# A change to a kernel

A Trainium2 kernel in Tile. Each change is traced through the code before it is run; then its result is given, and at the end why.

## The inputs

From the reference program:

~~~python
kernel_name = 'mk_adj_preln_d2_adj_512_4bbcff'
def setup_inputs(seed: int = 0):
    np.random.seed(seed)
    _w = jnp.asarray
    def _rec_inputs():
        import jax
        import jax.numpy as jnp
        _gk = jax.random.key(seed)
        x = -0.0003929 + 0.9999 * jax.random.normal(jax.random.fold_in(_gk, 1), (128, 128, 512), jnp.float32)
        _w = (1.0 + jnp.arange(128, dtype=jnp.float32)) ** -0.5
        _w = _w / _w.mean()
        _pij = jnp.clip(0.0625 * _w[:, None] * _w[None, :], 0.0, 1.0)
        _a = jax.random.uniform(jax.random.fold_in(_gk, 2), (128, 128)) < _pij
        _a = jnp.logical_or(_a, jnp.eye(128, dtype=bool))
        _af = _a.astype(jnp.float32)
        _af = _af * jax.random.uniform(jax.random.fold_in(_gk, 3), (128, 128), jnp.float32, 0.05, 1)
        adj = _af
        return x, adj
    x, adj = _rec_inputs()
    def _L0_gnn_setup():
        import jax, jax.numpy as jnp
        import numpy as np
        B, N, D, O = (8, 4096, 512, 512)
        key = jax.random.key(seed)
        k1, k2, k3, k4 = jax.random.split(key, 4)
        x = jax.random.normal(k1, (B, N, D), dtype=jnp.float32)
        adj = jax.random.uniform(k2, (N, N), dtype=jnp.float32)
        weight = jax.random.normal(k3, (D, O), dtype=jnp.float32) * 0.02
        bias = jax.random.normal(k4, (O,), dtype=jnp.float32) * 0.02
        return {'x': x, 'adj': adj, 'weight': weight, 'bias': bias}
    _L0_gnn_all = _L0_gnn_setup()
    _L0_gnn_in = {k: v for k, v in _L0_gnn_all.items() if k in ('weight', 'bias', )}
    del _L0_gnn_all
    def _L1_gnn_setup():
        import jax, jax.numpy as jnp
        import numpy as np
        B, N, D, H = (16, 1025, 512, 8)
        LN_EPS = 1e-05
        def _make_mask(key, n):
            n_proto = n - 1
            adj = jax.random.bernoulli(key, 0.03, (n_proto, n_proto)).astype(jnp.float32)
            adj = jnp.clip(adj + adj.T + jnp.eye(n_proto, dtype=jnp.float32), 0.0, 1.0)
            mask = jnp.zeros((n, n), dtype=jnp.float32)
            mask = mask.at[0, :].set(1.0).at[:, 0].set(1.0)
            mask = mask.at[1:, 1:].set(adj)
            return mask
        key = jax.random.key(seed)
        ks = jax.random.split(key, 7)
        s = 1.0 / np.sqrt(D)
        return {'x': jax.random.normal(ks[0], (B, N, D), dtype=jnp.float32), 'w_qkv': jax.random.uniform(ks[1], (D, 3 * D), dtype=jnp.float32, minval=-s, maxval=s), 'w_proj': jax.random.uniform(ks[2], (D, D), dtype=jnp.float32, minval=-s, maxval=s), 'b_proj': jnp.zeros((D,), dtype=jnp.float32), 'ln_gamma': jnp.ones((D,), dtype=jnp.float32), 'ln_beta': jnp.zeros((D,), dtype=jnp.float32), 'attn_mask': _make_mask(ks[3], N)}
    _L1_gnn_all = _L1_gnn_setup()
    _L1_gnn_in = {k: v for k, v in _L1_gnn_all.items() if k in ('w_qkv', 'w_proj', 'b_proj', 'ln_gamma', 'ln_beta', )}
    del _L1_gnn_all
    return {
        "x": x,
        "adj": adj,
        "L0_gnn_weight": _L0_gnn_in["weight"],
        "L0_gnn_bias": _L0_gnn_in["bias"],
        "L1_gnn_w_qkv": _L1_gnn_in["w_qkv"],
        "L1_gnn_w_proj": _L1_gnn_in["w_proj"],
        "L1_gnn_b_proj": _L1_gnn_in["b_proj"],
        "L1_gnn_ln_gamma": _L1_gnn_in["ln_gamma"],
        "L1_gnn_ln_beta": _L1_gnn_in["ln_beta"],
    }
~~~

## The kernel

This version passes the check below.

~~~python
import heapq
from contextlib import ExitStack
import concourse.bass as bass
import concourse.tile as tile
from concourse import mybir
from concourse.masks import make_identity
from concourse._compat import with_exitstack
F32 = mybir.dt.float32
AF = mybir.ActivationFunctionType
ALU = mybir.AluOpType
AX = mybir.AxisListType
P = 128
EPS = 1e-5
MASKED = 1e30
@with_exitstack
def kernel_body(
    ctx: ExitStack,
    tc: tile.TileContext,
    x: bass.AP,
    adj: bass.AP,
    w0: bass.AP,
    b0: bass.AP,
    w_qkv: bass.AP,
    w_proj: bass.AP,
    b_proj: bass.AP,
    gamma: bass.AP,
    beta: bass.AP,
    out: bass.AP,
):
    nc = tc.nc
    B, N, D = x.shape
    H = 8
    HD = D // H
    C = D // P
    G = 4
    Q, R = 4, 32
    F = D // 2
    assert N == P and HD * 2 == P and B % G == 0
    scale = HD ** -0.5
    const = ctx.enter_context(tc.tile_pool(name="const", bufs=1))
    work = ctx.enter_context(tc.tile_pool(name="work", bufs=2))
    stat = ctx.enter_context(tc.tile_pool(name="stat", bufs=8))
    dram = ctx.enter_context(tc.tile_pool(name="dram", bufs=3, space=bass.MemoryType.DRAM))
    psum = ctx.enter_context(tc.tile_pool(name="psum", bufs=1, space=bass.MemoryType.PSUM))
    ctx.enter_context(tc.manual_schedule())
    X, H0, YT, X1, X1D, H1, H1T, WQ, QKT, V, S, PT, OT, O, X1B, LEFT0, LEFT1, LEFT2 = ({} for _ in range(18))
    def load(i):
        X[i] = work.tile([P, D], F32, name="x", bufs=6)
        nc.sync.dma_start(out=X[i], in_=x[i])
    for i in range(2):
        load(i)
    adj_sb = const.tile([P, P], F32)
    nc.sync.dma_start(out=adj_sb, in_=adj)
    w0_sb = const.tile([P, 7, 2, F], F32)
    wp_sb = const.tile([P, 7, 2, F], F32)
    b0_b = const.tile([P, D], F32)
    bp_b = const.tile([P, D], F32)
    gamma_b = const.tile([P, D], F32)
    beta_b = const.tile([P, D], F32)
    def block(w, row, col):
        return w[row * F:(row + 1) * F, col:col + F].rearrange("(c p) o -> p c o", p=P)
    def load_square(w_sb, w):
        for k, row, col in ((0, 0, 0), (4, 0, F), (5, 1, 0), (3, 1, F)):
            nc.sync.dma_start(out=w_sb[:, k], in_=block(w, row, col))
    def broadcast(t, src):
        nc.sync.dma_start(out=t, in_=src.partition_broadcast(P))
    def combine(eng, b11, b12, b21, b22, t1, t2, t3, t4):
        eng.tensor_tensor(t1, b12, b11, op=ALU.subtract)
        eng.tensor_tensor(t2, b22, t1, op=ALU.subtract)
        eng.tensor_tensor(t3, b22, b12, op=ALU.subtract)
        eng.tensor_tensor(t4, b21, t2, op=ALU.subtract)
    def combine_square(eng, w):
        combine(eng, w[:, 0], w[:, 4], w[:, 5], w[:, 3], w[:, 1], w[:, 2], w[:, 4], w[:, 6])
    load_square(w0_sb, w0)
    for i in range(2, 4):
        load(i)
    broadcast(b0_b, b0)
    KINDS = range(3)
    def qkv_block(kind, row, col):
        return block(w_qkv, row, 2 * D + col * F if kind == 2 else col * D + kind * F)
    SUMS = {(kind, k): dram.tile([P, 2, F], F32, name=f"wt{kind}{k}", bufs=1) for kind in KINDS for k in (1, 2, 4, 6)}
    def combine_qkv(t, kind):
        bs, ts = ([work.tile([P, 2, 2, F], F32, name=n, bufs=1) for n in names] for names in (("sx", "pT"), ("s", "e")))
        bs, ts = ([t_[:, n] for t_ in ts_ for n in range(2)] for ts_ in (bs, ts))
        for n, b in enumerate(bs):
            nc.sync.dma_start(out=b, in_=qkv_block(kind, n // 2, n % 2))
        def sums():
            combine(nc.vector, *bs, *ts)
            for k, t_ in zip((1, 2, 4, 6), ts):
                nc.sync.dma_start(out=SUMS[kind, k], in_=t_)
        put(t, sums)
    def fetch(g, kind, k):
        t = WQ[g, kind, k] = work.tile([P, 2, F], F32, name="wq", bufs=5)
        plain = {0: (0, 0), 3: (1, 1), 5: (1, 0)}
        nc.sync.dma_start(out=t, in_=qkv_block(kind, *plain[k]) if k in plain else SUMS[kind, k])
    ident = const.tile([P, P], F32)
    make_identity(nc, ident)
    minus_half = const.tile([P, 1], F32)
    nc.vector.memset(minus_half, -0.5)
    adjT = const.tile([P, P], F32)
    maskb = const.tile([P, P], F32)
    def turn_adj():
        pa = psum.tile([P, P], F32, tag="at", name="pa", bufs=2)
        nc.tensor.transpose(pa, adj_sb, ident)
        nc.scalar.copy(adjT, pa)
    def make_mask():
        edge = const.tile([P, P], F32)
        some = const.tile([P, 1], F32)
        nc.vector.tensor_scalar(edge, adj_sb, 0.0, None, op0=ALU.not_equal)
        nc.vector.tensor_reduce(some, edge, AX.X, ALU.max)
        nc.vector.reciprocal(some, some)
        nc.vector.tensor_scalar(some, some, 0.0, None, op0=ALU.mult)
        nc.vector.tensor_scalar(edge, edge, 1.0, MASKED, op0=ALU.subtract, op1=ALU.mult)
        nc.vector.tensor_scalar(maskb, edge, some, None, op0=ALU.add)
    def stats_of(src):
        st = stat.tile([P, nc.vector.BN_STATS_DIM], F32, name="st")
        nc.vector.bn_stats(st, src)
        mv = stat.tile([P, nc.vector.BN_AGGR_DIM], F32, name="mv")
        nc.vector.bn_aggr(mv, st)
        ve = stat.tile([P, 1], F32, name="ve")
        nc.vector.tensor_scalar(ve, mv[:, 1:2], EPS, None, op0=ALU.add)
        rs = stat.tile([P, 1], F32, name="rs")
        nc.gpsimd.tensor_tensor(rs, ve, minus_half, op=ALU.pow)
        return mv[:, 0:1], rs
    def relu_norm(dst, src, mean, rs):
        shift = stat.tile([P, 1], F32, name="shift")
        nc.vector.tensor_scalar(shift, mean, rs, -1.0, op0=ALU.mult, op1=ALU.mult)
        nc.scalar.activation(dst, src, AF.Relu, bias=shift, scale=rs)
    def exchange(t, dst, src):
        w = src.shape[2]
        d = dram.tile([P, Q, w], F32, name=f"d{w}")
        nc.sync.dma_start(out=d, in_=src)
        put(t + 3, exchange_back, dst, d)
    def exchange_back(dst, d):
        for q in range(Q):
            nc.sync.dma_start(out=dst[q * R:(q + 1) * R, :, :],
                              in_=d[:, q, :].rearrange("(n r) w -> r n w", n=Q))
    def left_factors(t, gap, a11, a12, a21, a22, name):
        s1, s2, s3, s4 = (work.tile(list(a11.shape), F32, name=f"{name}{k}", bufs=1) for k in range(4))
        def combine(k, *a):
            put(t + k * gap, lambda: nc.gpsimd.tensor_tensor(*a[:3], op=a[3]))
        combine(0, s1, a21, a22, ALU.add)
        combine(1, s2, s1, a11, ALU.subtract)
        combine(2, s4, a12, s2, ALU.subtract)
        combine(3, s3, a11, a21, ALU.subtract)
        return a11, s1, s2, s4, s3, a12, a22
    PLAN = (("x", "start", 0), ("y", "start", 3), ("x", "start", 1), ("y", "add", 1), ("x", "add", 3),
            ("z", "add", 0), ("x", "start", 2))
    def seven(tags, product, start, results, after):
        banks = {}
        for k, (b, how, n) in enumerate(PLAN):
            t = yield
            first = k in (0, 1, 5)
            if first:
                banks[b] = psum.tile([P, 2, F], F32, tag=tags[b], name=f"p{tags[b]}", bufs=2 if b == "z" else 1)
            product(k, banks[b], first, k in (3, 5, 6))
            if how == "start":
                put(t + after, start, n, banks[b])
            else:
                put(t + after, add, results[n], banks[b])
    def add(c, p):
        nc.vector.tensor_tensor(c, p.rearrange("p a f -> p (a f)")[:, :c.shape[1]] if len(c.shape) == 2 else p, c,
                                op=ALU.add)
    def norm0(i, t):
        x_ = X[i]
        h0 = H0[i] = work.tile([P, D], F32, name="h0", bufs=2)
        mv, rs = stats_of(x_)
        put(t + 3.5, relu_norm, h0, x_, mv, rs)
        put(t + 5, lambda: nc.gpsimd.tensor_tensor(x_, x_, b0_b, op=ALU.add))
    def mix(i, t):
        p = psum.tile([P, C, P], F32, tag="at", name="pmix", bufs=2)
        for c in range(C):
            nc.tensor.matmul(p[:, c, :], lhsT=H0[i][:, c * P:(c + 1) * P], rhs=adjT, start=True, stop=True)
        del H0[i]
        if i % 2 == 0:
            YT[i // 2] = work.tile([P, C, 2, P], F32, name="yT")
        put(t + 1, nc.scalar.copy, YT[i // 2][:, :, i % 2, :], p)
    def pair_left(j, t, src, left, name):
        y = src.pop(j)
        left[j] = left_factors(t, 1.7, y[:, 0:2, 0, :], y[:, 2:4, 0, :], y[:, 0:2, 1, :], y[:, 2:4, 1, :], name)
    def pair_chain(left, w_sb, tiles, addend):
        def product(k, p, first, last):
            for c in range(2):
                nc.tensor.matmul(p[:, 0, :], lhsT=left[k][:, c, :], rhs=w_sb[:, k, c, :], start=first and c == 0,
                                 stop=last and c == 1, skip_group_check=True)
        results = [t[:, n * F:(n + 1) * F] for t in tiles for n in range(2)]
        def start(n, p):
            nc.vector.tensor_tensor(results[n], p[:, 0, :], addend[n // 2][:, n % 2 * F:(n % 2 + 1) * F], op=ALU.add)
        return seven({"x": "d0", "y": "d1", "z": "z"}, product, start, results, 1.0)
    def layer0(j):
        for b in (2 * j, 2 * j + 1):
            X1[b] = work.tile([P, D], F32, name="x1", bufs=3)
        return pair_chain(LEFT0.pop(j), w0_sb, (X1[2 * j], X1[2 * j + 1]), (X.pop(2 * j), X.pop(2 * j + 1)))
    def norm1(i, t):
        put(t + 3.5, norm1_out, i, t + 3.5, *stats_of(X1[i]))
    def norm1_out(i, t, mean, rs):
        h1 = work.tile([P, Q, C, R], F32, name="h1")
        relu_norm(h1.rearrange("p q c r -> p c q r"), X1[i].rearrange("p (c q r) -> p c q r", c=C, q=Q),
                  mean, rs)
        H1[i] = work.tile([P, Q, C * R], F32, name="h1x")
        exchange(t + 1.5, H1[i], h1.rearrange("p q c r -> p q (c r)"))
        nc.gpsimd.tensor_tensor(X1[i], X1[i], beta_b, op=ALU.add)
        X1D[i] = dram.tile([P, D], F32, name="x1d", bufs=16)
        nc.sync.dma_start(out=X1D[i], in_=X1.pop(i))
    def flip(i):
        g, j = divmod(i, G)
        if j == 0:
            H1T[g] = work.tile([P, C, G, P], F32, name="h1T")
        nc.vector.transpose(H1T[g][:, :, j, :].rearrange("p c (q r) -> p q c r", q=Q),
                            H1.pop(i).rearrange("p q (c r) -> p q c r", c=C))
    def group_left(g, t):
        h = H1T.pop(g)
        LEFT1[g] = left_factors(t, 2.8, h[:, 0:2, 0:2, :], h[:, 2:4, 0:2, :], h[:, 0:2, 2:4, :], h[:, 2:4, 2:4, :], "hsum")
    def qkv(g, kind):
        if kind == 0:
            QKT[g] = [work.tile([P, 2 * C, 2, P], F32, name="qkT", bufs=3) for _ in range(2)]
        if kind == 2:
            V[g] = [work.tile([P, 2, D], F32, name="v", bufs=3) for _ in range(2)]
            results = [t[:, :, n * F:(n + 1) * F] for t in V[g] for n in range(2)]
        else:
            results = [t[:, n * C + 2 * kind:n * C + 2 * kind + 2].rearrange("p m b n -> p m (b n)")
                       for t in QKT[g] for n in range(2)]
        def product(k, p, first, last):
            left, w = LEFT1[g][k], WQ.pop((g, kind, k))
            for half in range(2):
                for c in range(2):
                    if kind == 2:
                        lhsT, rhs = left[:, c, half, :], w[:, c, :]
                    else:
                        lhsT, rhs = w[:, c, half * P:(half + 1) * P], left[:, c].rearrange("p b n -> p (b n)")
                    nc.tensor.matmul(p[:, half, :], lhsT=lhsT, rhs=rhs, start=first and half == 0 and c == 0,
                                     stop=last and c == 1, skip_group_check=True)
        def start(n, p):
            nc.scalar.copy(results[n], p)
        odd = (3 * g + kind) % 2
        return seven({"x": f"c{odd}", "y": f"c{1 - odd}", "z": "z"}, product, start, results, 1.9)
    def scores(i, t):
        g, j = divmod(i, G)
        qk = QKT[g][j // 2]
        ps = [psum.tile([P, C, P], F32, tag="at", name=f"ps{e}", bufs=2) for e in range(2)]
        for c in range(C):
            for e in range(2):
                r = slice(e * HD, (e + 1) * HD)
                nc.tensor.matmul(ps[e][:, c, :], lhsT=qk[r, c, j % 2, :], rhs=qk[r, C + c, j % 2, :],
                                 start=True, stop=True)
        put(t + 1.2, softmax_mask, i, t + 1.2, ps)
    def softmax_mask(i, t, ps):
        s = work.tile([P, 2 * C, P], F32, name="s", bufs=1)
        m4 = maskb.unsqueeze(1).to_broadcast([P, C, P])
        for e in range(2):
            nc.vector.tensor_tensor(s[:, e * C:(e + 1) * C, :], ps[e], m4, op=ALU.add)
        mx = stat.tile([P, H], F32, name="mx")
        nc.vector.tensor_reduce(mx, s, AX.X, ALU.max)
        nc.vector.tensor_scalar(mx, mx, -scale, None, op0=ALU.mult)
        put(t + 3, softmax_exp, i, t + 3, s, mx)
    def softmax_exp(i, t, s, shift):
        e = work.tile([P, Q, H, R], F32, name="e", bufs=1)
        sm = stat.tile([P, H], F32, name="sm")
        def exps(heads):
            for h in heads:
                nc.scalar.activation(e[:, :, h, :], s[:, h, :].rearrange("p (q r) -> p q r", q=Q), AF.Exp,
                                     bias=shift[:, h:h + 1], scale=scale, accum_out=sm[:, h:h + 1])
        exps(range(H // 2))
        put(t + 2, exps, range(H // 2, H))
        put(t + 4.2, softmax_divide, i, t + 4.2, e, sm)
    def softmax_divide(i, t, e, sm):
        nc.vector.reciprocal(sm, sm)
        nc.gpsimd.tensor_tensor(e, e, sm.unsqueeze(1).unsqueeze(3).to_broadcast([P, Q, H, R]), op=ALU.mult)
        S[i] = work.tile([P, Q, H * R], F32, name="sx", bufs=1)
        exchange(t + 2, S[i], e.rearrange("p q h r -> p q (h r)"))
    def flip_probs(i):
        PT[i] = work.tile([P, 2 * C, P], F32, name="pT", bufs=1)
        nc.vector.transpose(PT[i].rearrange("p h (q r) -> p q h r", q=Q),
                            S.pop(i).rearrange("p q (h r) -> p q h r", h=H))
    def attend(i, t):
        v = V[i // G][i % G // 2][:, i % 2, :]
        p = psum.tile([P, C, P], F32, tag="at", name="po", bufs=2)
        for c in range(C):
            for e in range(2):
                h = (2 * c + e) * HD
                nc.tensor.matmul(p[e * HD:(e + 1) * HD, c, :], lhsT=v[:, h:h + HD],
                                 rhs=PT[i][:, e * C + c, :], start=True, stop=True)
        del PT[i]
        if i % 2 == 0:
            OT[i // 2] = work.tile([P, C, 2, P], F32, name="oT")
        put(t + 1.2, nc.scalar.copy, OT[i // 2][:, :, i % 2, :], p)
    def project(j):
        for b in (2 * j, 2 * j + 1):
            O[b] = work.tile([P, D], F32, name="o", bufs=3)
        return pair_chain(LEFT2.pop(j), wp_sb, (O[2 * j], O[2 * j + 1]), (bp_b, bp_b))
    def reload(i):
        X1B[i] = work.tile([P, D], F32, name="x1b", bufs=2)
        nc.sync.dma_start(out=X1B[i], in_=X1D.pop(i))
    def finish(i, t):
        o = O.pop(i)
        mean, rs = stats_of(o)
        t_ = work.tile([P, D], F32, name="t", bufs=2)
        nc.vector.scalar_tensor_tensor(t_, o, mean, gamma_b, op0=ALU.subtract, op1=ALU.mult)
        nc.gpsimd.tensor_tensor(o, o, X1B.pop(i), op=ALU.add)
        put(t + 6, finish_out, i, t_, rs, o)
    def finish_out(i, t_, rs, o):
        nc.vector.scalar_tensor_tensor(t_, t_, rs, o, op0=ALU.mult, op1=ALU.add)
        nc.sync.dma_start(out=out[i], in_=t_)
    SLOT, FILL, DRAIN = 18.2, 7.0, 10.0
    BEGIN, END = -3, B - 3
    later, count = [], [0]
    def put(t, f, *a):
        count[0] += 1
        heapq.heappush(later, (t, count[0], f, a))
    def when(i, part):
        n = SLOT if BEGIN <= i < END else FILL if i < BEGIN else DRAIN
        s = (i * SLOT if BEGIN <= i <= END else BEGIN * SLOT + (i - BEGIN) * FILL if i < BEGIN
             else END * SLOT + (i - END) * DRAIN)
        return s + part * n
    def at(i, part, f, n, top=B, timed=True):
        if 0 <= n < top:
            t = when(i, part)
            put(t, f, n, *((t,) if timed else ()))
    def run(make, times):
        c = []
        def step(t, k):
            if k == 0:
                c.append(make())
                next(c[0])
            try:
                c[0].send(t)
            except StopIteration:
                pass
        for k, t in enumerate(times):
            put(t, step, t, k)
    PAIR = (0.155, 0.30, 0.40, 0.54, 0.685, 0.79, 0.935)
    for i in range(-11, B + 4):
        at(i, 0.0, load, i + 13, timed=False)
        at(i, 0.0, scores, i)
        at(i, 0.35, mix, i + 10)
        at(i, 0.45, flip_probs, i - 1, timed=False)
        at(i, 0.52, norm0, i + 11)
        at(i, 0.735, attend, i - 1)
        if i % 2 == 0:
            j = (i + 8) // 2
            if 0 <= j < B // 2:
                put(when(i - 1, 0.35) + 2, pair_left, j, when(i - 1, 0.35) + 2, YT, LEFT0, "ysum")
                run(lambda j=j: layer0(j), [when(i, p) for p in PAIR])
                at(i, 0.97, norm1, 2 * j)
                at(i + 1, 0.3, norm1, 2 * j + 1)
            for b in (i + 6, i + 7):
                at(i, 0.57 + 0.05 * (b % 2), flip, b, timed=False)
        else:
            j = (i - 3) // 2
            if 0 <= j < B // 2:
                put(when(i - 1, 0.735) + 2, pair_left, j, when(i - 1, 0.735) + 2, OT, LEFT2, "osum")
                run(lambda j=j: project(j), [when(i, p) for p in PAIR])
                at(i, 0.5, reload, 2 * j, timed=False)
                at(i, 0.8, reload, 2 * j + 1, timed=False)
                at(i, 0.97, finish, 2 * j)
                at(i + 1, 0.3, finish, 2 * j + 1)
    steps = []
    for g in range(B // G):
        i = g * G - 3
        put(when(i - 1, 0.72), group_left, g, when(i - 1, 0.72))
        times = [when(i + n, p) for n in range(G) for p in (0.06, 0.205, 0.445, 0.59, 0.84) + ((0.97,) if n == 3 else ())]
        for kind in KINDS:
            run(lambda g=g, kind=kind: qkv(g, kind), times[7 * kind:7 * kind + 7])
        steps += [(t, g, n // 7, n % 7) for n, t in enumerate(times)]
    for n, (t, *a) in enumerate(steps):
        put(steps[n - 4][0] + 0.1 if n >= 4 else t - 10, fetch, *a)
    put(when(-10, 0.3), combine_square, nc.vector, w0_sb)
    put(when(-10, 0.2), turn_adj)
    put(when(-8, 0.9), make_mask)
    for kind, t in enumerate((when(-9, 0.2), when(-4, 0.0), when(-2, 0.1))):
        put(t, combine_qkv, t + 7, kind)
    put(when(-6, 0.5), load_square, wp_sb, w_proj)
    for t, src in ((beta_b, beta), (bp_b, b_proj), (gamma_b, gamma)):
        put(when(-8, 0.5), broadcast, t, src)
    put(when(-1, 0.5), combine_square, nc.gpsimd, wp_sb)
    while later:
        t, _, f, a = heapq.heappop(later)
        f(*a)
_INS = ["x", "adj", "L0_gnn_weight", "L0_gnn_bias", "L1_gnn_w_qkv", "L1_gnn_w_proj", "L1_gnn_b_proj",
        "L1_gnn_ln_gamma", "L1_gnn_ln_beta"]
_OUTS = [((128, 128, 512), "float32")]
def kernel(**inputs):
    import numpy as _np
    import concourse.bacc as _bacc
    import concourse.tile as _tile
    from concourse import mybir as _mybir
    from concourse.bass_utils import run_bass_kernel_spmd as _run
    nc = _bacc.Bacc("TRN2", target_bir_lowering=False, num_devices=1)
    arrays, args = {}, []
    for name in _INS:
        a = _np.ascontiguousarray(inputs[name])
        arrays[f"in_{name}_dram"] = a
        args.append(nc.dram_tensor(f"in_{name}_dram", a.shape, _mybir.dt.from_np(a.dtype), kind="ExternalInput").ap())
    for i, (shape, dtype) in enumerate(_OUTS):
        dt = _mybir.dt.from_np(_np.dtype(dtype))
        args.append(nc.dram_tensor(f"out_{i}_dram", shape, dt, kind="ExternalOutput").ap())
    with _tile.TileContext(nc) as tc:
        kernel_body(tc, *args)
    r = _run(nc, [arrays], core_ids=[0])
    got = tuple(r.results[0][f"out_{i}_dram"] for i in range(len(_OUTS)))
    return got[0]
~~~

## The check

Each version is built for the chip and then run in the instruction-level simulator with its race detector on. The run must end, and the outputs must be finite and agree with the reference within bounds. A version can fail by a data race, a semaphore race, a deadlock, NaN or inf, wrong values, a read of memory that it has not written, or a refusal by the build. The simulator fills memory that was never written with NaN and refuses most reads of bytes that still belong to an earlier tile. Tile gives a tile its slot at its first write; tiles of one tag take their slots in the order in which the code first writes them, while other ready work may be reordered; a deadlock over slots is found when the kernel is built.

## Change 1, to the kernel above

~~~diff
--- before.py
+++ after.py
@@ -80,7 +80,8 @@
         return block(w_qkv, row, 2 * D + col * F if kind == 2 else col * D + kind * F)
     SUMS = {(kind, k): dram.tile([P, 2, F], F32, name=f"wt{kind}{k}", bufs=1) for kind in KINDS for k in (1, 2, 4, 6)}
     def combine_qkv(t, kind):
-        bs, ts = ([work.tile([P, 2, 2, F], F32, name=n, bufs=1) for n in names] for names in (("sx", "pT"), ("s", "e")))
+        bs, ts = ([work.tile([P, 2, 2, F], F32, name=n, bufs=bufs) for n, bufs in names]
+                  for names in ((("sx", 1), ("pT", 2)), (("s", 2), ("e", 1))))
         bs, ts = ([t_[:, n] for t_ in ts_ for n in range(2)] for ts_ in (bs, ts))
         for n, b in enumerate(bs):
             nc.sync.dma_start(out=b, in_=qkv_block(kind, n // 2, n % 2))
@@ -95,12 +96,12 @@
         nc.sync.dma_start(out=t, in_=qkv_block(kind, *plain[k]) if k in plain else SUMS[kind, k])
     ident = const.tile([P, P], F32)
     make_identity(nc, ident)
-    minus_half = const.tile([P, 1], F32)
+    minus_half = const.tile([P, 2], F32)
     nc.vector.memset(minus_half, -0.5)
     adjT = const.tile([P, P], F32)
     maskb = const.tile([P, P], F32)
     def turn_adj():
-        pa = psum.tile([P, P], F32, tag="at", name="pa", bufs=2)
+        pa = psum.tile([P, P], F32, tag="at", name="pa", bufs=4)
         nc.tensor.transpose(pa, adj_sb, ident)
         nc.scalar.copy(adjT, pa)
     def make_mask():
@@ -112,25 +113,25 @@
         nc.vector.tensor_scalar(some, some, 0.0, None, op0=ALU.mult)
         nc.vector.tensor_scalar(edge, edge, 1.0, MASKED, op0=ALU.subtract, op1=ALU.mult)
         nc.vector.tensor_scalar(maskb, edge, some, None, op0=ALU.add)
-    def stats_of(src):
-        st = stat.tile([P, nc.vector.BN_STATS_DIM], F32, name="st")
-        nc.vector.bn_stats(st, src)
-        mv = stat.tile([P, nc.vector.BN_AGGR_DIM], F32, name="mv")
-        nc.vector.bn_aggr(mv, st)
-        ve = stat.tile([P, 1], F32, name="ve")
-        nc.vector.tensor_scalar(ve, mv[:, 1:2], EPS, None, op0=ALU.add)
-        rs = stat.tile([P, 1], F32, name="rs")
+    def stats_of(pair):
+        mv = stat.tile([P, 2, nc.vector.BN_AGGR_DIM], F32, name="mv")
+        for n, src in enumerate(pair):
+            st = stat.tile([P, nc.vector.BN_STATS_DIM], F32, name="st")
+            nc.vector.bn_stats(st, src)
+            nc.vector.bn_aggr(mv[:, n], st)
+        ve = stat.tile([P, 2], F32, name="ve")
+        nc.vector.tensor_scalar(ve, mv[:, :, 1], EPS, None, op0=ALU.add)
+        rs = stat.tile([P, 2], F32, name="rs")
         nc.gpsimd.tensor_tensor(rs, ve, minus_half, op=ALU.pow)
-        return mv[:, 0:1], rs
-    def relu_norm(dst, src, mean, rs):
-        shift = stat.tile([P, 1], F32, name="shift")
-        nc.vector.tensor_scalar(shift, mean, rs, -1.0, op0=ALU.mult, op1=ALU.mult)
-        nc.scalar.activation(dst, src, AF.Relu, bias=shift, scale=rs)
+        shift = stat.tile([P, 2], F32, name="shift")
+        def shifts():
+            nc.vector.scalar_tensor_tensor(shift, mv[:, :, 0], -1.0, rs, op0=ALU.mult, op1=ALU.mult)
+        return shifts, [dict(bias=shift[:, n:n + 1], scale=rs[:, n:n + 1]) for n in range(2)]
     def exchange(t, dst, src):
         w = src.shape[2]
         d = dram.tile([P, Q, w], F32, name=f"d{w}")
         nc.sync.dma_start(out=d, in_=src)
-        put(t + 3, exchange_back, dst, d)
+        put(t, exchange_back, dst, d)
     def exchange_back(dst, d):
         for q in range(Q):
             nc.sync.dma_start(out=dst[q * R:(q + 1) * R, :, :],
@@ -152,33 +153,40 @@
             t = yield
             first = k in (0, 1, 5)
             if first:
-                banks[b] = psum.tile([P, 2, F], F32, tag=tags[b], name=f"p{tags[b]}", bufs=2 if b == "z" else 1)
+                banks[b] = psum.tile([P, 2, F], F32, tag=tags[b], name="pz" if b == "z" else f"p{tags[b]}",
+                                      bufs=4 if b == "z" else 1)
             product(k, banks[b], first, k in (3, 5, 6))
             if how == "start":
-                put(t + after, start, n, banks[b])
+                put(t + after[k], start, n, banks[b])
             else:
-                put(t + after, add, results[n], banks[b])
+                put(t + after[k], add, results[n], banks[b])
     def add(c, p):
         nc.vector.tensor_tensor(c, p.rearrange("p a f -> p (a f)")[:, :c.shape[1]] if len(c.shape) == 2 else p, c,
                                 op=ALU.add)
-    def norm0(i, t):
-        x_ = X[i]
-        h0 = H0[i] = work.tile([P, D], F32, name="h0", bufs=2)
-        mv, rs = stats_of(x_)
-        put(t + 3.5, relu_norm, h0, x_, mv, rs)
-        put(t + 5, lambda: nc.gpsimd.tensor_tensor(x_, x_, b0_b, op=ALU.add))
+    def norm0(j, t):
+        pair = 2 * j, 2 * j + 1
+        shifts, args = stats_of([X[i] for i in pair])
+        put(t + 3, shifts)
+        def relu(i, arg):
+            h0 = H0[i] = work.tile([P, D], F32, name="h0", bufs=2)
+            nc.scalar.activation(h0, X[i], AF.Relu, **arg)
+        def bias(x_):
+            nc.gpsimd.tensor_tensor(x_, x_, b0_b, op=ALU.add)
+        for i, arg in zip(pair, args):
+            put(h0_at(i), relu, i, arg)
+            put(h0_at(i) + 2, bias, X[i])
     def mix(i, t):
-        p = psum.tile([P, C, P], F32, tag="at", name="pmix", bufs=2)
+        p = psum.tile([P, C, P], F32, tag="at", name="pmix", bufs=4)
         for c in range(C):
             nc.tensor.matmul(p[:, c, :], lhsT=H0[i][:, c * P:(c + 1) * P], rhs=adjT, start=True, stop=True)
         del H0[i]
         if i % 2 == 0:
             YT[i // 2] = work.tile([P, C, 2, P], F32, name="yT")
         put(t + 1, nc.scalar.copy, YT[i // 2][:, :, i % 2, :], p)
-    def pair_left(j, t, src, left, name):
+    def pair_left(j, t, gap, src, left, name):
         y = src.pop(j)
-        left[j] = left_factors(t, 1.7, y[:, 0:2, 0, :], y[:, 2:4, 0, :], y[:, 0:2, 1, :], y[:, 2:4, 1, :], name)
-    def pair_chain(left, w_sb, tiles, addend):
+        left[j] = left_factors(t, gap, y[:, 0:2, 0, :], y[:, 2:4, 0, :], y[:, 0:2, 1, :], y[:, 2:4, 1, :], name)
+    def pair_chain(left, w_sb, tiles, addend, x, y):
         def product(k, p, first, last):
             for c in range(2):
                 nc.tensor.matmul(p[:, 0, :], lhsT=left[k][:, c, :], rhs=w_sb[:, k, c, :], start=first and c == 0,
@@ -186,21 +194,28 @@
         results = [t[:, n * F:(n + 1) * F] for t in tiles for n in range(2)]
         def start(n, p):
             nc.vector.tensor_tensor(results[n], p[:, 0, :], addend[n // 2][:, n % 2 * F:(n % 2 + 1) * F], op=ALU.add)
-        return seven({"x": "d0", "y": "d1", "z": "z"}, product, start, results, 1.0)
+        return seven({"x": x, "y": y, "z": "at"}, product, start, results, [1.0] * 7)
     def layer0(j):
         for b in (2 * j, 2 * j + 1):
             X1[b] = work.tile([P, D], F32, name="x1", bufs=3)
-        return pair_chain(LEFT0.pop(j), w0_sb, (X1[2 * j], X1[2 * j + 1]), (X.pop(2 * j), X.pop(2 * j + 1)))
-    def norm1(i, t):
-        put(t + 3.5, norm1_out, i, t + 3.5, *stats_of(X1[i]))
-    def norm1_out(i, t, mean, rs):
+        return pair_chain(LEFT0.pop(j), w0_sb, (X1[2 * j], X1[2 * j + 1]), (X.pop(2 * j), X.pop(2 * j + 1)),
+                          "d0", "d1")
+    def norm1(j, t):
+        pair = 2 * j, 2 * j + 1
+        shifts, args = stats_of([X1[i] for i in pair])
+        put(t + 3, shifts)
+        for n, (i, arg) in enumerate(zip(pair, args)):
+            put(t + 3 + n, norm1_out, i, t + 3 + n, arg)
+    def norm1_out(i, t, arg):
         h1 = work.tile([P, Q, C, R], F32, name="h1")
-        relu_norm(h1.rearrange("p q c r -> p c q r"), X1[i].rearrange("p (c q r) -> p c q r", c=C, q=Q),
-                  mean, rs)
+        nc.scalar.activation(h1.rearrange("p q c r -> p c q r"), X1[i].rearrange("p (c q r) -> p c q r", c=C, q=Q),
+                             AF.Relu, **arg)
         H1[i] = work.tile([P, Q, C * R], F32, name="h1x")
-        exchange(t + 1.5, H1[i], h1.rearrange("p q c r -> p q (c r)"))
+        exchange(t + 4.5, H1[i], h1.rearrange("p q c r -> p q (c r)"))
+        put(t + 1.5, keep_x1, i)
+    def keep_x1(i):
         nc.gpsimd.tensor_tensor(X1[i], X1[i], beta_b, op=ALU.add)
-        X1D[i] = dram.tile([P, D], F32, name="x1d", bufs=16)
+        X1D[i] = dram.tile([P, D], F32, name="x1d", bufs=20)
         nc.sync.dma_start(out=X1D[i], in_=X1.pop(i))
     def flip(i):
         g, j = divmod(i, G)
@@ -210,7 +225,7 @@
                             H1.pop(i).rearrange("p q (c r) -> p q c r", c=C))
     def group_left(g, t):
         h = H1T.pop(g)
-        LEFT1[g] = left_factors(t, 2.8, h[:, 0:2, 0:2, :], h[:, 2:4, 0:2, :], h[:, 0:2, 2:4, :], h[:, 2:4, 2:4, :], "hsum")
+        LEFT1[g] = left_factors(t, 4, h[:, 0:2, 0:2, :], h[:, 2:4, 0:2, :], h[:, 0:2, 2:4, :], h[:, 2:4, 2:4, :], "hsum")
     def qkv(g, kind):
         if kind == 0:
             QKT[g] = [work.tile([P, 2 * C, 2, P], F32, name="qkT", bufs=3) for _ in range(2)]
@@ -233,26 +248,31 @@
         def start(n, p):
             nc.scalar.copy(results[n], p)
         odd = (3 * g + kind) % 2
-        return seven({"x": f"c{odd}", "y": f"c{1 - odd}", "z": "z"}, product, start, results, 1.9)
+        after = [1.9] * 7
+        if kind == 2:
+            after[1] = 6.2
+        return seven({"x": f"c{odd}", "y": f"c{1 - odd}", "z": "at"}, product, start, results, after)
     def scores(i, t):
         g, j = divmod(i, G)
         qk = QKT[g][j // 2]
-        ps = [psum.tile([P, C, P], F32, tag="at", name=f"ps{e}", bufs=2) for e in range(2)]
+        ps = [psum.tile([P, C, P], F32, tag="at", name=f"ps{e}", bufs=4) for e in range(2)]
         for c in range(C):
             for e in range(2):
                 r = slice(e * HD, (e + 1) * HD)
                 nc.tensor.matmul(ps[e][:, c, :], lhsT=qk[r, c, j % 2, :], rhs=qk[r, C + c, j % 2, :],
                                  start=True, stop=True)
-        put(t + 1.2, softmax_mask, i, t + 1.2, ps)
-    def softmax_mask(i, t, ps):
-        s = work.tile([P, 2 * C, P], F32, name="s", bufs=1)
+        put(t + 1, softmax_mask, i, ps)
+    def softmax_mask(i, ps):
+        s = work.tile([P, 2 * C, P], F32, name="s", bufs=2)
         m4 = maskb.unsqueeze(1).to_broadcast([P, C, P])
         for e in range(2):
             nc.vector.tensor_tensor(s[:, e * C:(e + 1) * C, :], ps[e], m4, op=ALU.add)
+        put(softmax_at(i), softmax_max, i, softmax_at(i), s)
+    def softmax_max(i, t, s):
         mx = stat.tile([P, H], F32, name="mx")
         nc.vector.tensor_reduce(mx, s, AX.X, ALU.max)
         nc.vector.tensor_scalar(mx, mx, -scale, None, op0=ALU.mult)
-        put(t + 3, softmax_exp, i, t + 3, s, mx)
+        put(t + 1.4, softmax_exp, i, t + 1.4, s, mx)
     def softmax_exp(i, t, s, shift):
         e = work.tile([P, Q, H, R], F32, name="e", bufs=1)
         sm = stat.tile([P, H], F32, name="sm")
@@ -267,14 +287,14 @@
         nc.vector.reciprocal(sm, sm)
         nc.gpsimd.tensor_tensor(e, e, sm.unsqueeze(1).unsqueeze(3).to_broadcast([P, Q, H, R]), op=ALU.mult)
         S[i] = work.tile([P, Q, H * R], F32, name="sx", bufs=1)
-        exchange(t + 2, S[i], e.rearrange("p q h r -> p q (h r)"))
+        exchange(max(t + 5, read_at(i)), S[i], e.rearrange("p q h r -> p q (h r)"))
     def flip_probs(i):
-        PT[i] = work.tile([P, 2 * C, P], F32, name="pT", bufs=1)
+        PT[i] = work.tile([P, 2 * C, P], F32, name="pT", bufs=2)
         nc.vector.transpose(PT[i].rearrange("p h (q r) -> p q h r", q=Q),
                             S.pop(i).rearrange("p q (h r) -> p q h r", h=H))
     def attend(i, t):
         v = V[i // G][i % G // 2][:, i % 2, :]
-        p = psum.tile([P, C, P], F32, tag="at", name="po", bufs=2)
+        p = psum.tile([P, C, P], F32, tag="at", name="po", bufs=4)
         for c in range(C):
             for e in range(2):
                 h = (2 * c + e) * HD
@@ -286,36 +306,36 @@
         put(t + 1.2, nc.scalar.copy, OT[i // 2][:, :, i % 2, :], p)
     def project(j):
         for b in (2 * j, 2 * j + 1):
-            O[b] = work.tile([P, D], F32, name="o", bufs=3)
-        return pair_chain(LEFT2.pop(j), wp_sb, (O[2 * j], O[2 * j + 1]), (bp_b, bp_b))
+            O[b] = work.tile([P, D], F32, name="o", bufs=4)
+        return pair_chain(LEFT2.pop(j), wp_sb, (O[2 * j], O[2 * j + 1]), (bp_b, bp_b), "d1", "d0")
     def reload(i):
         X1B[i] = work.tile([P, D], F32, name="x1b", bufs=2)
         nc.sync.dma_start(out=X1B[i], in_=X1D.pop(i))
-    def finish(i, t):
-        o = O.pop(i)
-        mean, rs = stats_of(o)
-        t_ = work.tile([P, D], F32, name="t", bufs=2)
-        nc.vector.scalar_tensor_tensor(t_, o, mean, gamma_b, op0=ALU.subtract, op1=ALU.mult)
-        nc.gpsimd.tensor_tensor(o, o, X1B.pop(i), op=ALU.add)
-        put(t + 6, finish_out, i, t_, rs, o)
-    def finish_out(i, t_, rs, o):
-        nc.vector.scalar_tensor_tensor(t_, t_, rs, o, op0=ALU.mult, op1=ALU.add)
-        nc.sync.dma_start(out=out[i], in_=t_)
-    SLOT, FILL, DRAIN = 18.2, 7.0, 10.0
-    BEGIN, END = -3, B - 3
+    def finish(j, t):
+        pair = 2 * j, 2 * j + 1
+        shifts, args = stats_of([O[i] for i in pair])
+        put(t + 3, shifts)
+        for n, (i, arg) in enumerate(zip(pair, args)):
+            put(t + 1 + 3 * n, lambda i=i: nc.gpsimd.tensor_tensor(X1B[i], X1B[i], O[i], op=ALU.add))
+            put(t + 3 + 3 * n, finish_out, i, t + 3 + 3 * n, arg)
+    def finish_out(i, t, arg):
+        n = work.tile([P, D], F32, name="t", bufs=2)
+        nc.scalar.activation(n, O.pop(i), AF.Identity, **arg)
+        put(t + 1.5, lambda: nc.gpsimd.tensor_tensor(n, n, gamma_b, op=ALU.mult))
+        put(t + 3, finish_last, i, n, X1B.pop(i))
+    def finish_last(i, n, x1):
+        nc.gpsimd.tensor_tensor(n, n, x1, op=ALU.add)
+        nc.sync.dma_start(out=out[i], in_=n)
+    SLOT, FILL = 17.8, 7.0
+    BEGIN, LAST = -3, B - G
     later, count = [], [0]
     def put(t, f, *a):
         count[0] += 1
         heapq.heappush(later, (t, count[0], f, a))
-    def when(i, part):
-        n = SLOT if BEGIN <= i < END else FILL if i < BEGIN else DRAIN
-        s = (i * SLOT if BEGIN <= i <= END else BEGIN * SLOT + (i - BEGIN) * FILL if i < BEGIN
-             else END * SLOT + (i - END) * DRAIN)
-        return s + part * n
-    def at(i, part, f, n, top=B, timed=True):
-        if 0 <= n < top:
-            t = when(i, part)
-            put(t, f, n, *((t,) if timed else ()))
+    def when(i, us):
+        if i < BEGIN:
+            return BEGIN * SLOT + (i - BEGIN + us / SLOT) * FILL
+        return i * SLOT + us
     def run(make, times):
         c = []
         def step(t, k):
@@ -328,51 +348,84 @@
                 pass
         for k, t in enumerate(times):
             put(t, step, t, k)
-    PAIR = (0.155, 0.30, 0.40, 0.54, 0.685, 0.79, 0.935)
-    for i in range(-11, B + 4):
-        at(i, 0.0, load, i + 13, timed=False)
-        at(i, 0.0, scores, i)
-        at(i, 0.35, mix, i + 10)
-        at(i, 0.45, flip_probs, i - 1, timed=False)
-        at(i, 0.52, norm0, i + 11)
-        at(i, 0.735, attend, i - 1)
-        if i % 2 == 0:
-            j = (i + 8) // 2
-            if 0 <= j < B // 2:
-                put(when(i - 1, 0.35) + 2, pair_left, j, when(i - 1, 0.35) + 2, YT, LEFT0, "ysum")
-                run(lambda j=j: layer0(j), [when(i, p) for p in PAIR])
-                at(i, 0.97, norm1, 2 * j)
-                at(i + 1, 0.3, norm1, 2 * j + 1)
-            for b in (i + 6, i + 7):
-                at(i, 0.57 + 0.05 * (b % 2), flip, b, timed=False)
+    def scores_at(i):
+        if i < LAST:
+            return when(i - i % 2, 2 + i % 2)
+        return when(LAST, 2) + (i - LAST) * 8.5
+    def softmax_at(i):
+        if i < LAST and i % 2:
+            return when(i, 0.5)
+        return scores_at(i) + 3
+    def h0_at(i):
+        return when(i - 11 - i % 2, 13.2 if i % 2 else 12)
+    def read_at(i):
+        return when(i + 1, 9) if i < LAST and i % 2 else 0
+    def flip_at(i):
+        if i < LAST:
+            return when(i + 1, 15) if i % 2 else when(i + 2, 7.4)
+        return scores_at(i) + 20.5
+    def attend_at(i):
+        if i < LAST:
+            return when(min(i - i % 2 + 4, LAST + 1), i % 2)
+        return scores_at(i) + 22
+    def stage(t, f, n, *a, bound=B):
+        if 0 <= n < bound:
+            put(t, f, n, *a)
+    PAIR = ((5.6, 8.2, 10.8, 12.5, 15.0, 15.9, 18.5), (3.2, 5.8, 8.4, 10.1, 12.7, 13.5, 16.1))
+    GROUP = (3.9, 6.5, 9.05, 13.3, 16.75), (1.5, 4.1, 6.7, 11.0, 14.4)
+    for i in range(-11, B):
+        stage(when(i, 0), load, i + 13)
+        t = when(i, (11.6, 9.2)[i % 2])
+        stage(t, mix, i + 10, t)
+        if i % 2:
+            stage(t - 4, norm0, (i + 11) // 2, t - 4, bound=B // 2)
+        if i >= 0:
+            put(scores_at(i), scores, i, scores_at(i))
+            put(flip_at(i), flip_probs, i)
+            put(attend_at(i), attend, i, attend_at(i))
+    idle = when(LAST, 13)
+    for j in range(B // 2):
+        a, b = 2 * j, 2 * j + 1
+        i = a - 8
+        t = when(i - 1, 12)
+        put(t, pair_left, j, t, 2.5, YT, LEFT0, "ysum")
+        run(lambda j=j: layer0(j), [when(i, p) for p in PAIR[0]])
+        put(when(i + 1, 2.2), norm1, j, when(i + 1, 2.2))
+        put(when(i + 2, 7.5), flip, a)
+        put(when(i + 2, 9), flip, b)
+        i = a + 5
+        t = attend_at(b) + 2
+        put(t, pair_left, j, t, 3.4 if i < LAST else 1, OT, LEFT2, "osum")
+        if i < LAST:
+            times = [when(i, p) for p in PAIR[1]]
+            end = when(i + 1, 1.2)
         else:
-            j = (i - 3) // 2
-            if 0 <= j < B // 2:
-                put(when(i - 1, 0.735) + 2, pair_left, j, when(i - 1, 0.735) + 2, OT, LEFT2, "osum")
-                run(lambda j=j: project(j), [when(i, p) for p in PAIR])
-                at(i, 0.5, reload, 2 * j, timed=False)
-                at(i, 0.8, reload, 2 * j + 1, timed=False)
-                at(i, 0.97, finish, 2 * j)
-                at(i + 1, 0.3, finish, 2 * j + 1)
+            times = [max(t, idle) + 1 + k * 1.4 for k in range(7)]
+            idle = times[6] + 1
+            end = times[6] + 2
+        run(lambda j=j: project(j), times)
+        put(end - 7, reload, a)
+        put(end - 4, reload, b)
+        put(end, finish, j, end)
     steps = []
     for g in range(B // G):
         i = g * G - 3
-        put(when(i - 1, 0.72), group_left, g, when(i - 1, 0.72))
-        times = [when(i + n, p) for n in range(G) for p in (0.06, 0.205, 0.445, 0.59, 0.84) + ((0.97,) if n == 3 else ())]
+        put(when(i - 1, 13), group_left, g, when(i - 1, 13))
+        times = sorted(when(i + n, p) for n in range(G) for p in GROUP[(i + n) % 2] + ((13.1,) if n == 0 else ()))
         for kind in KINDS:
             run(lambda g=g, kind=kind: qkv(g, kind), times[7 * kind:7 * kind + 7])
         steps += [(t, g, n // 7, n % 7) for n, t in enumerate(times)]
     for n, (t, *a) in enumerate(steps):
         put(steps[n - 4][0] + 0.1 if n >= 4 else t - 10, fetch, *a)
-    put(when(-10, 0.3), combine_square, nc.vector, w0_sb)
-    put(when(-10, 0.2), turn_adj)
-    put(when(-8, 0.9), make_mask)
-    for kind, t in enumerate((when(-9, 0.2), when(-4, 0.0), when(-2, 0.1))):
+    put(when(-10, 5), combine_square, nc.vector, w0_sb)
+    put(when(-10, 4), turn_adj)
+    put(when(-8, 16), make_mask)
+    for kind, t in enumerate((when(-9, 4), when(-4, 0), when(-2, 2))):
         put(t, combine_qkv, t + 7, kind)
-    put(when(-6, 0.5), load_square, wp_sb, w_proj)
+    put(when(-6, 9), load_square, wp_sb, w_proj)
     for t, src in ((beta_b, beta), (bp_b, b_proj), (gamma_b, gamma)):
-        put(when(-8, 0.5), broadcast, t, src)
-    put(when(-1, 0.5), combine_square, nc.gpsimd, wp_sb)
+        put(when(-8, 9), broadcast, t, src)
+    put(when(-1, 9), combine_square, nc.gpsimd, wp_sb)
     while later:
         t, _, f, a = heapq.heappop(later)
         f(*a)
~~~

### Trace

1. Diff by hunk.
- `combine_qkv`: tags `pT` and `s` go to 2 bufs, while `sx` and `e` stay at 1.
- `minus_half` becomes [P, 2]. The PSUM tag `at` goes to 4 bufs.
- `stats_of` takes a pair of images and returns `shifts` and activation arguments. `exchange` now puts its second half at the `t` it is given.
- `seven`: tag `z` becomes `at`, and `after` becomes a list per product.
- `norm0`, `norm1` and `finish` work on pairs. `keep_x1` is split off, and `x1d` has 20 bufs.
- `pair_chain` takes bank tags; `project` swaps `d0` and `d1`; `o` has 4 bufs.
- Softmax is split into mask and max. `finish_out` uses ScalarE Identity, then GpSimd.
- The timetable is rewritten: `when(i, us)` takes microseconds, `PAIR` and the end phase are changed, and `GROUP`, `scores_at`, `flip_at` and `attend_at` are new.

2. Do the PSUM banks fit? Tags c0, c1, d0 and d1 take one bank each and `at` takes four, which makes 8. The Trainium skill's PSUM page gives 8 banks per partition. Closed.

3. Does SBUF fit? Bytes per partition in `work`: x 12288, sx 4096, pT 8192, s 8192, e 4096, wq 10240, ysum 4096, osum 4096, hsum 8192, h0 4096, yT 8192, x1 6144, h1 4096, h1x 4096, h1T 16384, qkT 24576, v 12288, oT 8192, o 8192, x1b 4096, t 4096. The sum is 167936. `const`: 28672 + 8192 + 5·512 + two small tiles, about 39488. `stat`: 7 tags · 8 · 32 = 1792. The total is 209216 against about 212992 (208 KiB). It fits with about 3,600 bytes spare.

4. Are the new operands legal? `tensor_tensor(rs, ve, minus_half, op=ALU.pow)` is [P, 2] on all three sides, in SBUF. `scalar_tensor_tensor(shift, mv[:, :, 0], -1.0, rs, ...)` computes −mean·rs. Identity with that bias and scale gives (o − mean)·rs, then gamma and the x1 + beta + o term follow. The formula is unchanged, and GpSimd touches no PSUM.

5. Since `later` is drained by time, program order is the heap order, and a read placed before its write in that order gets no dependency on it. The timetable must therefore be checked in its compressed part too: for i < −3, `return BEGIN * SLOT + (i - BEGIN + us / SLOT) * FILL` scales the offset by 7/17.8 = 0.393, whereas additions made after the call are not scaled.

6. First trip, `norm0`, j = 0, i = −11. Relative to when(−11, 0): stats at 3.62 − 4 = −0.38, shifts at 2.62, Relu at 4.72 and 5.19. `mix` of image 0 is at 7 + 4.56 and of image 1 at 14 + 3.62. The next pair's `h0` is created at 14 + 4.72, after both mixes. With bufs=2 this closes.

7. `pair_left`, j = 0, at when(−9, 12). The copy of image 1 is at 3.62 + 1 = 4.62, and the first combine at 4.72. Relative to when(−8, 0) the combines fall at −2.28, 0.22, 2.72 and 5.22. Products k = 1..4 fall at 3.22, 4.25, 4.92 and 5.90 and use s1, s2, s4, s3. Each factor is written first. Closed, with 0.68 to spare on s3.

8. `layer0`, j = 0, i = −8. `PAIR[0]` scaled: 2.20, 3.22, 4.25, 4.92, 5.90, 6.25, 7.28. With `[1.0] * 7` the evacuations are start 0 at 3.20, start 3 at 4.22, start 1 at 5.25, add 1 at 5.92, add 3 at 6.90, add 0 at 7.25 and start 2 at 8.28. Each evacuation precedes the next accumulation into its bank (k = 2 at 4.25 follows 3.20; k = 6 at 7.28 follows 6.90). The accumulation itself is sound.

9. Is `X1[1]` complete when `norm1` reads it? `put(when(i + 1, 2.2), norm1, j, when(i + 1, 2.2))` with i = −8 calls when(−7, 2.2) = −53.4 + (−4 + 0.1236)·7 = −80.53. The last write is `start` for n = 2, from the plan's `("x", "start", 2)`: when(−8, 18.5) + 1.0 = −53.4 + (−5 + 1.0393)·7 + 1.0 = −80.12. So `norm1` is popped 0.41 earlier.

10. What does it read? `results = [t[:, n * F:(n + 1) * F] for t in tiles for n in range(2)]` makes n = 2 columns 0..255 of `X1[1]`. `shifts, args = stats_of([X1[i] for i in pair])` runs at once, and `nc.vector.bn_stats(st, src)` covers all 512 columns. At that point only columns 256..511 have been written, by start 3 and add 3. No earlier statement writes columns 0..255 of that tile, and `x1` has three bufs, so image 1 uses a slot not used before. The half is never-written memory. The later `start` is ordered after this read as write-after-read, so scheduling cannot mend it.

11. Is this the fill only? In steady state start 2 is at 18.5 + 1 = 19.5 and `norm1` at 17.8 + 2.2 = 20.0, which is right by 0.5. For i = −4, `norm1` is at −53.4 + 2.2 = −51.2 against −60.4 + 8.28 = −52.12, right again. For i = −8 and i = −6, pairs 0 and 1, it is wrong. The old timetable read image 2j + 1 at part 0.3 of the next slot (9.1 against 7.55), so the fault is new.

12. Remaining places. QKV kind 2 with `after[1] = 6.2`: k = 1 at 14.4, start at 20.6, k = 3 accumulates into that bank at 17.8 + 6.5 = 24.3; safe. X slots: image 2j is last read at when(2j−8, 10.8) + 1, before when(2j−7, 0), where its slot is reused; safe.

13. End phase: j = 60 has end = when(124, 24.4), and `finish_last` of image 120 is at 30.4. `reload` of image 122 is at 27.8 and needs the `x1b` slot of image 120, with bufs=2. The DMA on the sync queue must wait for a GpSimd add written later. That add needs nothing the sync queue issues in between, so if other ready work goes on there is no cycle. A build-time deadlock here stays possible, not shown.

14. Weighing: the certain fault is the `bn_stats` over the unwritten half of `X1[1]`, on the first trip and on every schedule. Its consequence would be NaN statistics for image 1, but the first thing wrong is the read of memory never written. The slot inversion at the end ranks below it. The forecast is a failure by a read of unwritten memory.

Verdict before the run: it reads memory that it has not written, or goes out of bounds (chance of passing: 4 in 100).

### Result

The version read memory that it had not written, or went out of bounds.

~~~text
RuntimeError: Attempt to read data for sbuf tensor x1_202 (id: 51) accessed memory that's partially uninitialized
~~~

## Trying a fix

Steps 9 and 10 found it: the `x1` tensor in the message, `x1_202`, is likely `X1[1]`, half unwritten when `bn_stats` covers it. A repair must keep `norm1` behind the last `start` of `layer0` in the compressed slots too, where that fixed 1.0 is not scaled.

~~~diff
--- before.py
+++ after.py
@@ -391,5 +391,6 @@
         put(t, pair_left, j, t, 2.5, YT, LEFT0, "ysum")
         run(lambda j=j: layer0(j), [when(i, p) for p in PAIR[0]])
-        put(when(i + 1, 2.2), norm1, j, when(i + 1, 2.2))
+        t = max(when(i + 1, 2.2), when(i, PAIR[0][6]) + 1.2)
+        put(t, norm1, j, t)
         put(when(i + 2, 7.5), flip, a)
         put(when(i + 2, 9), flip, b)
~~~

For i = -8, `norm1` moves to -79.92, behind the write at -80.12; i = -6 gains the same 0.2, and later pairs keep their time. The new risk is `flip`: image 1 is read back at -71.42 and flipped at -70.86; image 3 at -57.43 and -56.86. `keep_x1` still precedes the reuse of its slot. No tile grows, and the build had already succeeded. A second hidden fault in the timetable is the main doubt. Chance of passing: 88 in 100.

The patched version passed the check.

The pass confirms the order: `norm1` now follows the last `start` of `layer0` in the compressed slots, so the unwritten half is cured; the patched version was not run on a chip. Only pairs 0 and 1 move, and every part of the change stays. The run also shows that their later `flip` calls still find their data; for image 3 the read-back recounts to −57.42, not −57.43, still before its flip at −56.86. The same rule shows no other read placed before its producer in the printed timetable.

## Why change 1 failed

The deciding rule comes from the code: entries run in heap order, and a read written before its producer has no producer to wait for. Before the change, image 2j + 1 was read on its own, at part 0.3 of the next slot: 9.1 against 7.55 in the fill. A chip would be harmed too (not run): the statistics of the second image would use stale bytes.

The trace in hindsight. Steps 9 and 10 decided it: −80.53 against −80.12 recounts, as does the choice of columns 0..255 of `X1[1]`. Step 11 also recounts: i = −6 gives −66.53 against −66.12, wrong; i = −4 gives −51.2 against −52.12, right; steady state 20.0 against 19.5.

The SBUF sum of 209216 bytes and the PSUM count of 8 banks hold.

Step 13 left open a deadlock over `x1b` slots. Such a deadlock is found at build, and the failing version had already reached the simulator; the patched version keeps the same `reload` and `finish` lines and passes, so that doubt is settled. It likewise keeps the `at` banks, the pow on pairs and `after[1] = 6.2`.

To carry over. When a timetable compresses offsets but not the delays added to them, recompute each consumer against its last producer in the compressed part, above all when a consumer now reads two tiles at once.
